# A change to a kernel

A Trainium2 kernel in raw Bass. Each change is traced through the code before it is run; then its result is given, and at the end why.

## The inputs

From the reference program:

~~~python
kernel_name = 'mk_gnn_resnorm_d2_gnn_r8_8c7efd'
~~~

The reference program's inputs, by name, type and shape:

~~~text
x: float32 [6250, 160]
src: int32 [200000]
dst: int32 [200000]
edge_attr_4: float32 [200000, 4]
edge_attr_8: float32 [200000, 8]
node_vec1: float32 [6250, 1]
L0_gnn_W_sc_s: float32 [64, 64]
L0_gnn_W_sc_v: float32 [32, 32]
L0_gnn_W1_s: float32 [64, 64]
L0_gnn_W1_v: float32 [32, 32]
L0_gnn_W2_s: float32 [96, 64]
L0_gnn_W2_v: float32 [96, 32]
L0_gnn_W3: float32 [96, 1]
L0_gnn_fcW1: float32 [8, 64]
L0_gnn_fcW2: float32 [64, 192]
L1_gnn_W1: float32 [64, 64]
L1_gnn_W2: float32 [32, 64]
L1_gnn_W3: float32 [64, 32]
L1_gnn_W4: float32 [32, 32]
L1_gnn_W5: float32 [32, 32]
L1_gnn_Ws: float32 [64, 64]
L1_gnn_Wv: float32 [32, 32]
~~~

## The kernel

This version passes the check below. Parts that the changes do not touch are left out, as marked.

~~~python
from contextlib import ExitStack
import numpy as np
import concourse.bass as bass
from concourse import mybir
ALU = mybir.AluOpType
ACT = mybir.ActivationFunctionType
F32 = mybir.dt.float32
I32 = mybir.dt.int32
AX = mybir.AxisListType
P = 128
NODES, EDGES = 6250, 200000
MUL0, MUL1 = 64, 32
D = MUL0 + 3 * MUL1
NY = 4
RAD, HID = 8, 64
WNUM = 2 * MUL0 + 2 * MUL1
CH = 7
CHUNK = CH * P
NCH = -(-EDGES // CHUNK)
RING = 4
assert NCH % RING == 0
TILES = NCH * CH
EPAD = TILES * P
WIN = P // NY
FRONT = (CH + 1) // 2
SPAN = FRONT * P
G = 7
NT = -(-NODES // P)
NG = NT // G
XT_RING = 3
assert NG * G == NT and NG % XT_RING == 1
LOOPS = NCH // RING
ROW = NY * D
BLOCKS = ROW // P
PIECE = 512
TOTAL_ROWS = (LOOPS - 1) * PIECE
BATCH = 5
EARLY, LATE = 2, (LOOPS - 1) // BATCH - 2
EARLY_NODES = EARLY * BATCH * PIECE // NY
assert TOTAL_ROWS >= (NODES + WIN) * NY
PROD = 2 * D
OUTS = (1 + D, D)
INV3, INV6 = 1 / np.sqrt(3.0), 1 / np.sqrt(6.0)
MIX = 1 / np.sqrt(MUL0 + MUL1)
C1 = np.sqrt(3.0 / (MUL0 + 2 * MUL1))
LIN_S, LIN_V = 1 / np.sqrt(MUL0), 1 / np.sqrt(MUL1)
NEIGHBORS = 10.0
EPS = 1e-5
TURN = 2 * np.pi
TURN_HI = 6.28125
TURN_MID = float(np.float32(TURN - TURN_HI))
TURN_LO = float(TURN - TURN_HI - TURN_MID)
ROUND = 1.5 * 2.0**23
PI_IN = 3.1415925
def load_and_embed(nc, io, keep):
    with ExitStack() as ctx:
        def sb(name, shape, dt=F32):
            return ctx.enter_context(nc.sbuf_tensor(name, shape, dt))
        def sem(name):
            return ctx.enter_context(nc.semaphore(name))
# ... lines 61 to 67 left out
        warm = sb("warm", [P, 1])
        range_rows = sb("range_rows", [NCH // 2, 2, 2], I32)
        least = sb("least", [P, 2, 2 * LOOPS])
        banks = ctx.enter_context(nc.psum_tensor("embed_banks", [P, G, 512], F32))
# ... lines 72 to 92 left out
        def _(sp):
            def load_columns(g):
                h, cols = g % XT_RING, slice(g * (G * P), (g + 1) * (G * P))
                sp.dma_start(xt_a[:, h, :], io["x_t"][0:P, cols]).then_inc(xt_in[h], 16)
                sp.dma_start(xt_b[:, h, :], io["x_t"][P:D, cols]).then_inc(xt_in[h], 16)
            def clear(k):
                rows = keep["total0"][k * (BATCH * PIECE):(k + 1) * (BATCH * PIECE), :]
                sp.dma_start(rows.rearrange("(k p r) f -> p k (r f)", p=P, r=PIECE // P),
                             keep["zeros"][:].unsqueeze(1).broadcast_to([P, BATCH, PIECE // P * D])
                             ).then_inc(keep["early_zeros"], 16)
            sp.dma_start(embed_a[:], io["embed_a"]).then_inc(embed_in, 16)
            sp.dma_start(embed_b[:], io["embed_b"]).then_inc(embed_in, 16)
            load_columns(0)
            sp.dma_start(keep["attr"][:], io["attr"]).then_inc(attr_in, 16)
            load_columns(1)
            load_columns(2)
            for name, place in weights:
                sp.dma_start(place[:], io[name]).then_inc(weights_in, 16)
            for g in range(XT_RING, NG):
                sp.wait_ge(embedded, (g - XT_RING + 1) * G)
                load_columns(g)
            sp.wait_ge(zeros_made, 1)
            clear(0)
            sp.wait_ge(rows_stored, 16 * NG)
            for k in range(1, EARLY):
                clear(k)
        @block.tensor
        def _(pe):
            pe.wait_ge(embed_scaled, 2)
            def embed_group(g, i, h):
                pe.wait_ge(xt_in[h], i * 32 + 32)
                for t in range(G):
                    pe.wait_ge(self_out, g * G + (t + 1))
                    out = banks[:, t, 0:2 * D].rearrange("p (a f) -> p a f", a=2)
                    cols = slice(t * P, t * P + P)
                    pe.matmul(out[:, :, 0:P], xt_a[:, h, cols], embed_a[:], start=True, stop=True)
                    pe.matmul(out[:, :, P:], xt_b[:, h, cols], embed_b[:], start=True, stop=True).then_inc(embedded, 1)
            with pe.Fori(0, NG // XT_RING) as i:
                for h in range(XT_RING):
                    embed_group(i * XT_RING + h, i, h)
            embed_group(NG - 1, NG // XT_RING, 0)
        @block.scalar
        def _(act):
            act.wait_ge(zeros_made, 1)
            nc.scalar.activation(warm[:], keep["zeros"][:, 0:1], ACT.Copy)
            act.wait_ge(attr_in, 16)
            with act.Fori(0, NG) as g:
                for t in range(G):
                    n = g * G + t
                    act.wait_ge(embedded, n + 1)
                    nc.scalar.activation(keep["rows"][:, bass.ds(n, 1), :].rearrange("p t f -> p (t f)"),
                                         banks[:, t, 0:D], ACT.Copy, scale=keep["attr"][:, bass.ds(n, 1)]
                                         ).then_inc(rows_out, 1)
                act.wait_ge(rows_out, g * G + G)
                act.dma_start(keep["src_table"].rearrange("(t p) f -> p t f", p=P)[:, bass.ds(g * G, G), :],
                              keep["rows"][:, bass.ds(g * G, G), :]).then_inc(rows_stored, 16)
            act.wait_ge(rows_stored, 16 * NG)
        @block.vector
        def _(dve):
            nc.vector.memset(keep["zeros"][:], 0.0).then_inc(zeros_made, 1)
            nc.vector.memset(least[:], float(NODES))
            dve.sem_inc(self_out, G)
            dve.wait_ge(embed_in, 32)
            nc.vector.tensor_scalar(embed_a[0:MUL0], embed_a[0:MUL0], float(LIN_S), None, ALU.mult)
            nc.vector.tensor_scalar(embed_a[MUL0:], embed_a[MUL0:], float(LIN_V), None,
                                    ALU.mult).then_inc(embed_scaled, 1)
            nc.vector.tensor_scalar(embed_b[:], embed_b[:], float(LIN_V), None, ALU.mult).then_inc(embed_scaled, 1)
            dve.wait_ge(chunks_in, 16)
            nc.vector.tensor_reduce(range_rows[:, :, 0], dst_chunks[:], AX.X, ALU.min)
            nc.vector.tensor_reduce(range_rows[:, :, 1], dst_chunks[:], AX.X, ALU.max).then_inc(ranges_made, 1)
            dve.wait_ge(attr_in, 16)
            def take_self(groups):
                with dve.Fori(*groups) as g:
                    for t in range(G):
                        n = g * G + t
                        dve.wait_ge(rows_out, n + 1)
                        nc.vector.tensor_scalar(keep["sc"][:, bass.ds(n, 1), :].rearrange("p t f -> p (t f)"),
                                                banks[:, t, D:2 * D], keep["attr"][:, bass.ds(n, 1)], None,
                                                ALU.mult).then_inc(self_out, 1)
            take_self((0, 3))
            dve.wait_ge(ranges_in, 16)
            nc.vector.tensor_copy(keep["first_node"][:], keep["ranges"][:].rearrange("p (c r) -> p c r", r=2)[:, :, 0])
            dve.drain()
            nc.vector.tensor_reduce(least[:, 0, 0:LOOPS], keep["first_node"][:].rearrange("p (l r) -> p l r", r=RING),
                                    AX.X, ALU.min)
            reach, at = 1, 0
            while reach < LOOPS:
                dve.drain()
                nc.vector.tensor_tensor(least[:, 1 - at, 0:LOOPS], least[:, at, 0:LOOPS],
                                        least[:, at, reach:reach + LOOPS], ALU.min)
                reach, at = 2 * reach, 1 - at
            for first, then in ((1 / P, -(P - 1) / (2 * P)), (1.0, ROUND), (1.0, -ROUND)):
                dve.drain()
                nc.vector.tensor_scalar(least[:, at, 0:LOOPS], least[:, at, 0:LOOPS], first, then, ALU.mult, ALU.add)
            dve.drain()
            nc.vector.tensor_copy(keep["ready"][:], least[:, at, 0:LOOPS])
            take_self((3, 5))
            dve.wait_ge(dst_in, 16)
            nc.vector.tensor_copy(keep["dst"][:], dst_int[:])
            dve.wait_ge(weights_in, 16 * len(weights))
            nc.vector.tensor_scalar(keep["fc2"][:], keep["fc2"][:], float(1 / np.sqrt(HID)), None, ALU.mult)
            nc.vector.tensor_tensor(keep["map0"][:], keep["map0"][:],
                                    map0_scale[:].broadcast_to([P, BLOCKS, OUTS[0]]), ALU.mult)
            dve.drain()
            nc.vector.tensor_scalar(keep["map0"][:, :, 0:1], keep["map0"][:, :, 0:1], 0.1, None, ALU.mult)
            take_self((5, NG))
        @block.gpsimd
        def _(pool):
            pool.dma_start(dst_chunks[:], io["dst_chunks"]).then_inc(chunks_in, 16)
            pool.dma_start(keep["src"][:], io["src"]).then_inc(src_in, 16)
            pool.dma_start(dst_int[:], io["dst"]).then_inc(dst_in, 16)
            pool.wait_ge(ranges_made, 1)
            pool.dma_start(keep["range_table"].rearrange("a (p q) -> (a p) q", q=4),
                           range_rows[:].rearrange("p a b -> p (a b)")).then_inc(ranges_stored, 16)
            pool.wait_ge(ranges_stored, 16)
            pool.dma_start(keep["ranges"][:], keep["range_table"].broadcast_to([P, 2 * NCH])).then_inc(ranges_in, 16)
            for part in range(2):
                if part == 0:
                    pool.wait_ge(embedded, 3 * G)
                else:
                    pool.wait_ge(rows_stored, 16 * NG)
                half = slice(part * (TILES // 2), (part + 1) * (TILES // 2))
                pool.dma_start(keep["y"][:, half, :], io["y"][:, half, :]).then_inc(keep["y_in"], 16)
            pool.wait_ge(src_in, 16)
            pool.wait_ge(dst_in, 16)
            pool.wait_ge(ranges_in, 16)
def sum_over_edges(nc, io, keep, layer, result=None):
    weighted = layer == 0
    table = keep["src_table"] if weighted else keep["x1_table"]
    total = keep["total0"] if weighted else keep["total1"]
    width = PROD if weighted else D
    with ExitStack() as ctx:
        def sb(name, shape, dt=F32):
            return ctx.enter_context(nc.sbuf_tensor(f"{name}{layer}", shape, dt))
        def sem(name):
            return ctx.enter_context(nc.semaphore(f"{name}{layer}"))
        def psum(name, shape):
            return ctx.enter_context(nc.psum_tensor(f"{name}{layer}", shape, F32))
# ... lines 231 to 239 left out
        moments = sb("moments", [P, 2])
        norm = sb("norm", [P, 4])
        window = psum("window", [P, 512])
        turn_bank = psum("turn_bank", [P, 512])
        map_bank = psum("map_bank", [P, 512])
        if weighted:
            product = sb("product", [P, 2, CH, PROD])
            radial = sb("radial", [2 * RAD, 2, SPAN])
# ... lines 248 to 259 left out
        chunk_begun = sem("chunk_begun")
        spread_ready = sem("spread_ready")
        window_ready = sem("window_ready")
        window_added = sem("window_added")
        slab_in = sem("slab_in")
        slab_stored = sem("slab_stored")
        all_stored = sem("all_stored")
        late_rows_seen = sem("late_rows_seen")
        totals_complete = sem("totals_complete")
        sums_in = sem("sums_in")
        transposed = sem("transposed")
        turned_out = sem("turned_out")
        mapped = sem("mapped")
        results_out = sem("results_out")
        relus_used = sem("relus_used")
        var_ready = sem("var_ready")
        std_ready = sem("std_ready")
        normed = sem("normed")
        result_stored = sem("result_stored")
        zeros_in_loop = sem("zeros_in_loop")
        next_zeros = sem("next_zeros")
        block = ctx.enter_context(nc.Block())
        node_map = keep["map0"] if weighted else keep["map1"]
        outs = OUTS[layer]
        results = map_bank[:, P:P + outs]
        banks_of = [[0, 1], [4, 5], [6], [2, 3]]
        NB = len(banks_of)
        def node_counter(eng, name):
            counter = eng.alloc_register(f"{name}{layer}")
            eng.reg_mov(counter, 0)
            return counter
        def tile_of(eng, counter):
            return eng.snap(counter, min_val=0, max_val=NT - 1)
        def if_ready(eng, i, counter, work):
            ready = eng.value_load(keep["ready"][0:1, bass.ds(i, 1)])
            tile = tile_of(eng, counter)
            with eng.If(ready > tile):
                work(tile)
                eng.reg_add(counter, counter, 1)
        def if_begun(eng, begun, counter, work):
            first, tile = eng.snap(begun), tile_of(eng, counter)
            with eng.If(first > tile):
                work(tile)
                eng.reg_add(counter, counter, 1)
        def over_rest(eng, counter, *works):
            with eng.Fori(tile_of(eng, counter), NT) as tile:
                for work in works:
                    work(tile)
        def over_chunks(eng, step):
            with eng.Fori(0, NCH // RING - 1) as i:
                for h in range(RING):
                    step(i * RING + h, i, h)
            for h in range(RING):
                step(NCH - RING + h, NCH // RING - 1, h)
        def is_last(c, ahead):
            return isinstance(c, int) and c + ahead >= NCH
        def lap(i, h, ring):
            return i * (RING // ring) + (h // ring + 1)
        def bounds(eng, c, addressed=False):
            known = dict(min_val=0, max_val=NODES - 1) if addressed else {}
            lo = eng.value_load(keep["ranges"][0:1, bass.ds(c * 2, 1)], **known)
            hi = eng.value_load(keep["ranges"][0:1, bass.ds(c * 2 + 1, 1)], **known)
            return lo, hi
        def stage_indices(copy, c, h):
            copy(indices[:, h, :], keep["src"][:, bass.ds(c * CH, CH)]).then_inc(indices_ready, 1)
        @block.gpsimd
        def _(pool):
            def gather(c, h):
                pool.wait_ge(indices_ready, c + 1)
                pool.sem_inc(gathers_begun, 1)
                for k in range(CH):
                    pool.indirect_dma_start(
                        gathered[:, h, k, :], None, table,
                        bass.IndirectOffsetOnAxis(indices[:, h, k:k + 1], axis=0),
                    ).then_inc(rows_in[h], 16)
            for c in range(RING):
                gather(c, c)
            def gather_ahead(c, i, h):
                if is_last(c, RING):
                    return
                if weighted:
                    pool.wait_ge(w_used, (c + 1) * NB)
                else:
                    pool.wait_ge(chunk_begun, c + 2)
                gather(c + RING, h)
            over_chunks(pool, gather_ahead)
        @block.sync
        def _(sp):
            passes = sp.alloc_register(f"sp_passes{layer}")
            sp.reg_mov(passes, 0)
            if weighted:
                sp.wait_ge(keep["early_zeros"], 16 * EARLY)
            sp.dma_start(slab[:], total[0:P, :]).then_inc(slab_stored, 16)
            begun = node_counter(sp, "sp_begun")
            def load_node(tile):
                n = sp.snap(passes)
                sp.wait_ge(slab_stored, n * 16 + 16)
                sp.sem_inc(totals_complete, 1)
                sp.wait_ge(transposed, tile + 1)
                sp.dma_start(sums[:], total[0:NT * P * NY, :].rearrange("(t p d) f -> t p (d f)", p=P, d=NY)[
                    bass.ds(tile, 1)].rearrange("t p f -> p (t f)")).then_inc(sums_in, 16)
            def add_windows(c, early=False):
                lo, hi = bounds(sp, c, addressed=True)
                if early:
                    with sp.If(hi >= EARLY_NODES - WIN):
                        sp.wait_ge(zeros_in_loop, 16 * BATCH * LATE)
                        sp.sem_inc(late_rows_seen, 1)
                with sp.Fori(lo, hi + 1, WIN) as base:
                    n = sp.snap(passes)
                    rows = total[bass.ds(base * NY, P), :]
                    sp.wait_ge(slab_stored, n * 16 + 16)
                    sp.dma_start(slab[:], rows).then_inc(slab_in, 16)
                    sp.wait_ge(window_added, n + 2)
                    sp.dma_start(rows, slab[:]).then_inc(slab_stored, 16)
                    sp.reg_add(passes, passes, 1)
            def loop_step(i, early=False):
                if_ready(sp, i, begun, load_node)
                for h in range(RING):
                    add_windows(i * RING + h, early)
            if weighted:
                with sp.Fori(0, LATE) as i:
                    loop_step(i, early=True)
                sp.wait_ge(zeros_in_loop, 16 * BATCH * LATE)
            with sp.Fori(LATE if weighted else 0, LOOPS) as i:
                loop_step(i)
            over_rest(sp, begun, load_node)
            n = sp.snap(passes)
            sp.wait_ge(slab_stored, n * 16 + 16)
            sp.sem_inc(all_stored, 1)
        @block.tensor
        def _(pe):
            def make_hidden(c, i, h):
                pe.wait_ge(radial_in[h % 2], lap(i, h, 2) * 32)
                if not (isinstance(c, int) and c == 0):
                    pe.wait_ge(hid_active, c)
                pe.matmul(hid_bank[:, 0:SPAN], keep["fc1"][:], radial[:, h % 2, :],
                          start=True, stop=True).then_inc(hid_ready, 1)
# ... lines 397 to 427 left out
            def turn_node(tile):
                pe.wait_ge(sums_in, tile * 16 + 16)
                pe.wait_ge(results_out, tile + 1)
                for k in range(BLOCKS):
                    out = turn_bank[:, k * P:(k + 1) * P] if k < BLOCKS - 1 else map_bank[:, 0:P]
                    mm = pe.transpose(out, sums[:, k * P:(k + 1) * P], keep["identity"][:])
                mm.then_inc(transposed, 1)
            def map_node(tile):
                pe.wait_ge(turned_out, tile + 1)
                for k in range(BLOCKS):
                    mm = pe.matmul(results, turned[:, k * P:(k + 1) * P], node_map[:, k, :],
                                   start=(k == 0), stop=(k == BLOCKS - 1))
                mm.then_inc(mapped, 1)
            begun, done = node_counter(pe, "pe_begun"), node_counter(pe, "pe_done")
            pe.sem_inc(transposed, 1)
            if weighted:
                make_hidden(0, 0, 0)
                make_weights(0)
                make_hidden(1, 0, 1)
            def step(c, i, h):
                if weighted and not is_last(c, 1):
                    make_weights(c + 1)
                if weighted and not is_last(c, 2):
                    make_hidden(c + 2, i, h + 2)
                sum_windows(c, i, h)
                if h == 1:
                    if_ready(pe, i, begun, turn_node)
                if h == 2:
                    if_begun(pe, begun, done, map_node)
# ... lines 457 to 459 left out
        def _(act):
            def turn_out(tile):
                act.wait_ge(transposed, tile + 2)
                nc.scalar.copy(turned[:, 0:512], turn_bank[:])
                nc.scalar.copy(turned[:, 512:], map_bank[:, 0:P]).then_inc(turned_out, 1)
            def take_results(tile):
                act.wait_ge(mapped, tile + 1)
                if weighted:
                    nc.scalar.copy(keep["rows"][:, bass.ds(tile, 1), :].rearrange("p t f -> p (t f)"), results[:, 1:])
                    nc.scalar.copy(keep["angle"][:, bass.ds(tile, 1)], results[:, 0:1]).then_inc(results_out, 1)
                else:
                    act.wait_ge(relus_used, tile + 1)
                    nc.scalar.activation(relus[:], results, ACT.Relu).then_inc(results_out, 1)
            begun, done = node_counter(act, "act_begun"), node_counter(act, "act_done")
            act.sem_inc(results_out, 1)
            if not weighted:
                closed = node_counter(act, "act_closed")
                def close_node(tile):
                    act.wait_ge(var_ready, tile + 1)
                    nc.scalar.activation(norm[:, 1:2], norm[:, 0:1], ACT.Sqrt).then_inc(std_ready, 1)
                    act.wait_ge(normed, tile + 1)
                    act.dma_start(result.rearrange("(t p) f -> p t f", p=P)[:, bass.ds(tile, 1), :],
                                  keep["rows"][:, bass.ds(tile, 1), :]).then_inc(result_stored, 16)
                for c in range(RING):
                    stage_indices(nc.scalar.copy, c, c)
                def stage_ahead(c, i, h):
                    if not is_last(c, RING):
                        act.wait_ge(rows_in[h], lap(i, h, RING) * (16 * CH))
                        stage_indices(nc.scalar.copy, c + RING, h)
                    if h == 1:
                        if_ready(act, i, begun, turn_out)
                    if h == 2:
                        if_begun(act, begun, done, take_results)
                    if h == 3:
                        if_begun(act, begun, closed, close_node)
                over_chunks(act, stage_ahead)
                over_rest(act, begun, turn_out, take_results, close_node)
                act.wait_ge(result_stored, 16 * NT)
                return
            def load_radial(c, h):
                for rows, at, n in ((slice(0, RAD), 0, SPAN), (slice(RAD, 2 * RAD), SPAN, CHUNK - SPAN)):
                    act.dma_start(radial[rows, h % 2, 0:n],
                                  io["radial_t"][:, bass.ds(c * CHUNK + at, n)]).then_inc(radial_in[h % 2], 16)
            act.wait_ge(pad_cleared, 1)
            load_radial(0, 0)
            load_radial(1, 1)
            def activate(c, i, h):
                if not (isinstance(c, int) and c == 0):
                    act.wait_ge(w_ready, c * NB)
                act.wait_ge(hid_ready, c + 1)
                nc.scalar.activation(hidden[:], hid_bank[:, 0:SPAN], ACT.Silu,
                                     scale=float(1 / np.sqrt(RAD))).then_inc(hid_active, 1)
                if not is_last(c, 2):
                    load_radial(c + 2, h)
            def clear(table, at):
                return act.dma_start(table[bass.ds(at, PIECE), :].rearrange("(p r) f -> p (r f)", p=P),
                                     keep["zeros"][:])
            def loop_step(i, late=False):
                for h in range(1, RING + 1):
                    activate(i * RING + h, i, h)
                    if h == 2:
                        clear(keep["total1"], i * PIECE).then_inc(next_zeros, 16)
                    if late:
                        for k in (0, 1) if h == 1 else (h,):
                            clear(total, (i * BATCH + (EARLY * BATCH + k)) * PIECE).then_inc(zeros_in_loop, 16)
                    if h == 3:
                        if_ready(act, i, begun, turn_out)
                    if h == 4:
                        if_begun(act, begun, done, take_results)
            activate(0, 0, 0)
            with act.Fori(0, LATE) as i:
                loop_step(i, late=True)
            with act.Fori(LATE, LOOPS - 1) as i:
                loop_step(i)
            for h in range(1, RING):
                activate(NCH - RING + h, LOOPS - 1, h)
            if_ready(act, LOOPS - 1, begun, turn_out)
            if_begun(act, begun, done, take_results)
            over_rest(act, begun, turn_out, take_results)
            act.wait_ge(next_zeros, 16 * (LOOPS - 1))
        @block.vector
        def _(dve):
            passes = dve.alloc_register(f"dve_passes{layer}")
            dve.reg_mov(passes, 0)
            def weigh(c, i, h):
                slot, half = h % RING, h % 2
                dve.wait_ge(rows_in[slot], lap(i, h, RING) * (16 * CH))
                if not is_last(c, RING):
                    stage_indices(nc.vector.tensor_copy, c + RING, slot)
                for b, tiles in enumerate(banks_of):
                    m, pair = len(tiles), slice(tiles[0], tiles[-1] + 1)
                    dve.wait_ge(w_ready, c * NB + b + 1)
                    w = w_banks[:, b, 0:m * WNUM].rearrange("p (t w) -> p t w", t=m)
                    nc.vector.tensor_tensor(
                        product[:, half, pair, :].rearrange("p t (a f) -> p t a f", a=2)[:, :, :, 0:MUL0],
                        w[:, :, 0:2 * MUL0].rearrange("p t (a f) -> p t a f", a=2),
                        gathered[:, slot, pair, 0:MUL0].unsqueeze(2).broadcast_to([P, m, 2, MUL0]), ALU.mult)
                    for j, k in enumerate(tiles):
                        last = nc.vector.tensor_tensor(
                            product[:, half, k, :].rearrange("p (a f) -> p a f", a=2)[:, :, MUL0:D].rearrange(
                                "p a (c u) -> p a c u", c=3),
                            w[:, j, 2 * MUL0:].rearrange("p (a u) -> p a u", a=2).unsqueeze(2).broadcast_to(
                                [P, 2, 3, MUL1]),
                            gathered[:, slot, k, MUL0:D].rearrange("p (c u) -> p c u", c=3).unsqueeze(1).broadcast_to(
                                [P, 2, 3, MUL1]), ALU.mult)
                    last.then_inc(w_used, 1)
            def make_spread(c):
                dve.drain()
                for k in range(CH):
                    ins = nc.vector.scalar_tensor_tensor(
                        spread[:, k, :].rearrange("p (n d) -> p n d", d=NY),
                        keep["node_of_column"][:].rearrange("p (n d) -> p n d", d=NY),
                        offset[:, k:k + 1],
                        keep["y"][:, bass.ds(c * CH + k, 1), :].broadcast_to([P, WIN, NY]),
                        ALU.is_equal, ALU.mult)
                    if k in (1, CH - 1):
                        ins.then_inc(spread_ready, 1)
            def add_window(n):
                dve.wait_ge(slab_in, n * 16 + 16)
                dve.wait_ge(window_ready, n + 1)
                if not weighted:
                    nc.vector.tensor_tensor(slab[:], window[:, 0:D], slab[:], ALU.add).then_inc(window_added, 1)
                else:
                    nc.vector.scalar_tensor_tensor(slab[:], window[:, 0:D], keep["harmonic_mask"][:, 0:1],
                                                   slab[:], ALU.mult, ALU.add)
                    dve.drain()
                    nc.vector.scalar_tensor_tensor(slab[:], window[:, D:PROD], keep["harmonic_mask"][:, 1:2],
                                                   slab[:], ALU.mult, ALU.add).then_inc(window_added, 1)
                dve.reg_add(passes, passes, 1)
            def sum_windows(c, between):
                nc.vector.tensor_scalar(offset[:], keep["dst"][:, bass.ds(c * CH, CH)],
                                        keep["first_node"][:, bass.ds(c, 1)], None,
                                        ALU.subtract).then_inc(chunk_begun, 1)
                n = dve.snap(passes)
# ... lines 594 to 596 left out
                add_window(n)
                with dve.If(hi - lo >= WIN):
                    with dve.Fori(lo + WIN, hi + 1, WIN):
                        n = dve.snap(passes)
                        nc.vector.tensor_scalar(offset[:], offset[:], float(-WIN), None, ALU.add)
                        make_spread(c)
                        add_window(n)
            if weighted:
                dve.wait_ge(keep["y_in"], 32)
            dve.sem_inc(window_added, 1)
            if weighted:
                nc.vector.memset(radial[:, :, CHUNK - SPAN:], 0.0)
                dve.drain().then_inc(pad_cleared, 1)
                for c in range(RING):
                    stage_indices(nc.vector.tensor_copy, c, c)
                weigh(0, 0, 0)
            def normalise_node(tile):
                row = keep["rows"][:, bass.ds(tile, 1), :].rearrange("p t f -> p (t f)")
                dve.wait_ge(results_out, tile + 2)
                nc.vector.scalar_tensor_tensor(row, row, 2.0, relus[:], ALU.mult, ALU.add).then_inc(relus_used, 1)
                dve.drain()
                nc.vector.bn_stats(stats6[:], row)
                dve.drain()
                nc.vector.bn_aggr(moments[:], stats6[:])
                dve.drain()
                nc.vector.tensor_scalar(norm[:, 0:1], moments[:, 1:2], EPS, None, ALU.add).then_inc(var_ready, 1)
                dve.wait_ge(std_ready, tile + 1)
                nc.vector.reciprocal(norm[:, 2:3], norm[:, 1:2])
                dve.drain()
                nc.vector.scalar_tensor_tensor(norm[:, 3:4], moments[:, 0:1], -1.0, norm[:, 2:3], ALU.mult, ALU.mult)
                dve.drain()
                nc.vector.tensor_scalar(row, row, norm[:, 2:3], norm[:, 3:4], ALU.mult, ALU.add).then_inc(normed, 1)
            def step(c, i, h):
                if weighted and not is_last(c, 1):
                    sum_windows(c, lambda: weigh(c + 1, i, h + 1))
                else:
                    sum_windows(c, lambda: None)
                if not weighted and h == 3:
                    if_ready(dve, i, begun, normalise_node)
            if not weighted:
                begun = node_counter(dve, "dve_begun")
                dve.sem_inc(relus_used, 1)
            over_chunks(dve, step)
            if not weighted:
                over_rest(dve, begun, normalise_node)
def close_layer_0(nc, io, keep):
    with ExitStack() as ctx:
        def sb(name, shape, dt=F32):
            return ctx.enter_context(nc.sbuf_tensor(name, shape, dt))
        def sem(name):
            return ctx.enter_context(nc.semaphore(name))
        x = sb("x_rows", [P, NT, D])
        ang = sb("ang", [P, NT])
        turns = sb("turns", [P, NT])
        below = sb("below", [P, NT])
        angles = sb("angles", [P, 2, NT])
        sines = sb("sines", [P, 2, NT])
        sine_attr = sb("sine_attr", [P, NT])
        stats6 = sb("row_stats6", [P, G, 6])
        stats2 = sb("row_stats2", [P, G, 2])
        stats = sb("row_stats", [P, NT, 2])
        norm = sb("row_norm", [P, 4, NT])
        mid_s = sb("mid_s", [MUL0, ROW])
        mid_v = sb("mid_v", [MUL1, 3, ROW])
        end_s = sb("end_s", [MUL0, MUL0])
        end_v = sb("end_v", [MUL1, MUL1])
        map1_scale = sb("map1_scale", [P, BLOCKS, 4])
        mix_banks = ctx.enter_context(nc.psum_tensor("mix_banks", [P, 2, 512], F32))
        x_in = sem("x_in")
        mids_in = sem("mids_in")
        mixed = sem("mixed")
        angles_ready = sem("angles_ready")
        sines_ready = sem("sines_ready")
        scaled_ready = sem("sine_attr_ready")
        weighted = sem("rows_weighted")
        var_ready = sem("row_var_ready")
        std_ready = sem("row_std_ready")
        shift_ready = sem("shift_ready")
        normed = sem("rows_normed")
        x1_stored = sem("x1_stored")
        block = ctx.enter_context(nc.Block())
        def row(place, n):
            return place[:, bass.ds(n, 1), :].rearrange("p t f -> p (t f)")
        def rows_of(place, g):
            return place[:, bass.ds(g * G, G), :].rearrange("p t f -> p (t f)")
        @block.sync
        def _(sp):
            for at, n in ((0, G), (G, 2 * G), (3 * G, 4 * G)):
                sp.dma_start(x[:, at:at + n, :], io["x"][:, at:at + n, :]).then_inc(x_in, 16)
            for place, name in ((mid_s, "mid_s"), (mid_v, "mid_v"), (end_s, "end_s"), (end_v, "end_v"),
                                (map1_scale, "map1_scale")):
                sp.dma_start(place[:], io[name]).then_inc(mids_in, 16)
            with sp.Fori(0, NG) as g:
                sp.wait_ge(normed, g + 1)
                sp.dma_start(keep["x1_table"].rearrange("(t p) f -> p t f", p=P)[:, bass.ds(g * G, G), :],
                             keep["rows"][:, bass.ds(g * G, G), :]).then_inc(x1_stored, 16)
            sp.wait_ge(x1_stored, 16 * NG)
        @block.tensor
        def _(pe):
            pe.wait_ge(mids_in, 16 * 5)
            for k in range(BLOCKS):
                cols = slice(k * P, (k + 1) * P)
                pe.matmul(mix_banks[:, 0, k * MUL0:(k + 1) * MUL0], mid_s[:, cols], end_s[:], start=True, stop=True)
                for c in range(3):
                    at = (k * 3 + c) * MUL1
                    mm = pe.matmul(mix_banks[:, 1, at:at + MUL1], mid_v[:, c, cols], end_v[:], start=True, stop=True)
            mm.then_inc(mixed, 1)
        @block.scalar
        def _(act):
            act.wait_ge(angles_ready, 1)
            nc.scalar.activation(sines[:], angles[:], ACT.Sin).then_inc(sines_ready, 1)
            nc.scalar.activation(norm[:, 1, 0:1], keep["zeros"][:, 0:1], ACT.Sqrt)
            act.wait_ge(scaled_ready, 1)
            def weigh(g):
                for place, factor in ((keep["rows"], sine_attr[:, :]), (keep["sc"], sines[:, 1, :])):
                    for t in range(G):
                        n = g * G + t
                        ins = nc.scalar.activation(row(place, n), row(place, n), ACT.Copy,
                                                   scale=factor[:, bass.ds(n, 1)])
                    ins.then_inc(weighted, 1)
            def root(g):
                act.wait_ge(var_ready, g + 1)
                at = bass.ds(g * G, G)
                nc.scalar.activation(norm[:, 1, at], norm[:, 0, at], ACT.Sqrt).then_inc(std_ready, 1)
            def normalise(g):
                act.wait_ge(shift_ready, g + 1)
                for t in range(G):
                    n = g * G + t
                    ins = nc.scalar.activation(row(keep["rows"], n), row(keep["rows"], n), ACT.Identity,
                                               bias=norm[:, 3, bass.ds(n, 1)], scale=norm[:, 2, bass.ds(n, 1)])
                ins.then_inc(normed, 1)
            weigh(0)
            with act.Fori(0, NG - 1) as g:
                weigh(g + 1)
                root(g)
                normalise(g)
            root(NG - 1)
            normalise(NG - 1)
        @block.vector
        def _(dve):
            vv = nc.vector
            vv.tensor_tensor(ang[:], keep["angle"][:], keep["attr"][:], ALU.mult)
            dve.drain()
            vv.tensor_scalar(turns[:], ang[:], float(1 / TURN), ROUND, ALU.mult, ALU.add)
            dve.drain()
            vv.tensor_scalar(turns[:], turns[:], -ROUND, None, ALU.add)
            for part in (TURN_HI, TURN_MID, TURN_LO):
                dve.drain()
                vv.scalar_tensor_tensor(ang[:], turns[:], -part, ang[:], ALU.mult, ALU.add)
            dve.drain()
            vv.tensor_scalar(below[:], ang[:], float(np.pi / 2), float(-TURN), ALU.is_gt, ALU.mult)
            vv.tensor_scalar(angles[:, 1, :], ang[:], float(np.pi / 2), None, ALU.add)
            vv.tensor_scalar(angles[:, 0, :], ang[:], PI_IN, -PI_IN, ALU.min, ALU.max)
            dve.drain()
            vv.tensor_tensor(angles[:, 1, :], angles[:, 1, :], below[:], ALU.add)
            dve.drain()
            vv.tensor_scalar(angles[:, 1, :], angles[:, 1, :], PI_IN, -PI_IN, ALU.min,
                             ALU.max).then_inc(angles_ready, 1)
            dve.wait_ge(sines_ready, 1)
            vv.tensor_tensor(sine_attr[:], sines[:, 0, :], keep["attr"][:], ALU.mult).then_inc(scaled_ready, 1)
            dve.wait_ge(x_in, 16 * 3)
            def add(g):
                dve.wait_ge(weighted, g * 2 + 1)
                vv.tensor_tensor(rows_of(keep["rows"], g), rows_of(keep["rows"], g), rows_of(x, g), ALU.add)
                dve.drain()
                dve.wait_ge(weighted, g * 2 + 2)
                vv.tensor_tensor(rows_of(keep["rows"], g), rows_of(keep["rows"], g), rows_of(keep["sc"], g), ALU.add)
            def take_stats(g):
                dve.drain()
                for t in range(G):
                    vv.bn_stats(stats6[:, t, :], row(keep["rows"], g * G + t))
                dve.drain()
                for t in range(G):
                    vv.bn_aggr(stats2[:, t, :], stats6[:, t, :])
                dve.drain()
                at = bass.ds(g * G, G)
                vv.tensor_copy(stats[:, at, :], stats2[:])
                vv.tensor_scalar(norm[:, 0, at], stats2[:, :, 1], EPS, None, ALU.add).then_inc(var_ready, 1)
            def make_shift(g):
                at = bass.ds(g * G, G)
                dve.wait_ge(std_ready, g + 1)
                vv.reciprocal(norm[:, 2, at], norm[:, 1, at])
                dve.drain()
                vv.scalar_tensor_tensor(norm[:, 3, at], stats[:, at, 0], -1.0, norm[:, 2, at],
                                        ALU.mult, ALU.mult).then_inc(shift_ready, 1)
            add(0)
            take_stats(0)
            with dve.Fori(0, NG - 1) as g:
                add(g + 1)
                make_shift(g)
                take_stats(g + 1)
            dve.wait_ge(mixed, 1)
            vv.tensor_tensor(keep["map1"][:, :, 0:MUL0],
                             mix_banks[:, 0, 0:BLOCKS * MUL0].rearrange("p (k f) -> p k f", k=BLOCKS),
                             map1_scale[:, :, 0:1].broadcast_to([P, BLOCKS, MUL0]), ALU.mult)
            vv.tensor_tensor(keep["map1"][:, :, MUL0:].rearrange("p k (c u) -> p k c u", c=3),
                             mix_banks[:, 1, 0:BLOCKS * 3 * MUL1].rearrange("p (k c u) -> p k c u", k=BLOCKS, c=3),
                             map1_scale[:, :, 1:].unsqueeze(3).broadcast_to([P, BLOCKS, 3, MUL1]), ALU.mult)
            make_shift(NG - 1)
def build(nc, io, out):
    with ExitStack() as ctx:
        def sb(name, shape, dt=F32):
            return ctx.enter_context(nc.sbuf_tensor(name, shape, dt))
        keep = {
            "rows": sb("rows", [P, NT, D]),
            "sc": sb("self_rows", [P, NT, D]),
            "angle": sb("angle", [P, NT]),
            "attr": sb("node_attr", [P, NT]),
            "src": sb("edge_src", [P, TILES + CH], I32),
            "dst": sb("edge_dst", [P, TILES]),
            "y": sb("edge_y", [P, TILES, NY]),
            "ranges": sb("ranges", [P, 2 * NCH], I32),
            "first_node": sb("first_node", [P, NCH]),
            "ready": sb("ready", [P, LOOPS], I32),
            "fc1": sb("fc1", [2 * RAD, 2 * HID]),
            "fc2": sb("fc2", [2 * HID, WNUM]),
            "map0": sb("map0", [P, BLOCKS, OUTS[0]]),
            "map1": sb("map1", [P, BLOCKS, OUTS[1]]),
            "node_of_column": sb("node_of_column", [P, P]),
            "identity": sb("identity", [P, P]),
            "harmonic_mask": sb("harmonic_mask", [P, 2]),
            "zeros": sb("zeros", [P, PIECE // P * D]),
            "y_in": ctx.enter_context(nc.semaphore("y_in")),
            "early_zeros": ctx.enter_context(nc.semaphore("early_zeros")),
            "src_table": nc.dram_tensor("src_table", (NT * P, D), F32, kind="Internal").ap(),
            "x1_table": nc.dram_tensor("x1_table", (NT * P, D), F32, kind="Internal").ap(),
            "total0": nc.dram_tensor("total0", (TOTAL_ROWS, D), F32, kind="Internal").ap(),
            "total1": nc.dram_tensor("total1", (TOTAL_ROWS, D), F32, kind="Internal").ap(),
            "range_table": nc.dram_tensor("range_table", (1, 2 * NCH), I32, kind="Internal").ap(),
        }
        load_and_embed(nc, io, keep)
        sum_over_edges(nc, io, keep, 0)
        close_layer_0(nc, io, keep)
        sum_over_edges(nc, io, keep, 1, out)
def kernel(**inputs):
    import numpy as np
    import concourse.bacc as bacc
    from concourse.bass_utils import run_bass_kernel_spmd
    f = {name: np.asarray(a) for name, a in inputs.items()}
    def by_node(a):
        full = np.zeros((NT * P, a.shape[1]), a.dtype)
        full[:NODES] = a
        return np.ascontiguousarray(full.reshape(NT, P, -1).transpose(1, 0, 2))
    def by_edge(a, fill=0):
        full = np.full((EPAD, a.shape[1]), fill, a.dtype)
        full[:EDGES] = a
        return full
    def in_tiles(a):
        return np.ascontiguousarray(a.reshape(TILES, P, -1).transpose(1, 0, 2))
    def by_component(a):
        v = a[:, MUL0:].reshape(len(a), MUL1, 3).transpose(0, 2, 1)
        return np.concatenate([a[:, :MUL0], v.reshape(len(a), 3 * MUL1)], axis=1)
    def scalars(d):
        return slice(d * D, d * D + MUL0)
    def vectors(d, c):
        at = d * D + MUL0 + c * MUL1
        return slice(at, at + MUL1)
    def in_blocks(a):
        return np.ascontiguousarray(a.reshape(BLOCKS, P, -1).transpose(1, 0, 2))
    x, y = by_component(f["x"]), f["edge_attr_4"]
    x_t = np.zeros((D, NT * P), x.dtype)
    x_t[:, :NODES] = x.T
    embed = np.zeros((D, 2, D), x.dtype)
    for a, kind in enumerate(("W1", "W_sc")):
        embed[:MUL0, a, :MUL0] = f[f"L0_gnn_{kind}_s"]
        for c in range(3):
            embed[vectors(0, c), a, vectors(0, c)] = f[f"L0_gnn_{kind}_v"]
    map0 = np.zeros((ROW, OUTS[0]), x.dtype)
    map0_scale = np.full((ROW, 1), MIX / np.sqrt(NEIGHBORS), np.float32)
    mid_s = np.zeros((MUL0, ROW), x.dtype)
    mid_v = np.zeros((MUL1, 3, ROW), x.dtype)
    map1_scale = np.full((ROW, 4), C1 * LIN_V * INV3, np.float32)
    map1_scale[:, 0] = MIX * LIN_S
    map0[scalars(0), 0:1], map0[scalars(0), 1:1 + MUL0] = f["L0_gnn_W3"][:MUL0], f["L0_gnn_W2_s"][:MUL0]
    mid_s[:, scalars(0)] = f["L1_gnn_W1"].T
    for c in range(3):
# ... lines 873 to 883 left out
        for d, comp, sign in ((b, a, 1.0), (a, b, -1.0)):
            mid_v[:, c, vectors(1 + d, comp)] = f["L1_gnn_W5"].T
            map1_scale[vectors(1 + d, comp), 1 + c] = sign * C1 * LIN_V * INV6
    fc1 = np.zeros((2 * RAD, 2 * HID), x.dtype)
    fc1[:RAD, :HID] = fc1[RAD:, HID:] = f["L0_gnn_fcW1"]
    dst = by_edge(f["dst"].astype(np.int32)[:, None], f["dst"][-1])
# ... lines 890 to 914 left out
    io = {name: nc.dram_tensor(f"in_{name}", a.shape, mybir.dt.from_np(a.dtype), kind="ExternalInput").ap()
          for name, a in arrays.items()}
    out = nc.dram_tensor("out_rows", (NT * P, D), F32, kind="ExternalOutput").ap()
    build(nc, io, out)
    run = run_bass_kernel_spmd(nc, [{f"in_{name}": a for name, a in arrays.items()}], core_ids=[0])
    rows = run.results[0]["out_rows"][:NODES]
# ... lines 921 to 923 left out
~~~

## The check

Each version is built for the chip and then run in the instruction-level simulator with its race detector on. The run must end, and the outputs must be finite and agree with the reference within bounds. A version can fail by a data race, a semaphore race, a deadlock, NaN or inf, wrong values, a read of memory that it has not written, or a refusal by the build. The simulator fills memory that was never written with NaN and refuses most reads of bytes that still belong to an earlier tile.

## Change 1, to the kernel above

~~~diff
--- before.py
+++ after.py
@@ -278,6 +278,7 @@
         result_stored = sem("result_stored")
         zeros_in_loop = sem("zeros_in_loop")
         next_zeros = sem("next_zeros")
+        x_in = sem("x_in")
         block = ctx.enter_context(nc.Block())
         node_map = keep["map0"] if weighted else keep["map1"]
         outs = OUTS[layer]
@@ -514,7 +515,10 @@
             def clear(table, at):
                 return act.dma_start(table[bass.ds(at, PIECE), :].rearrange("(p r) f -> p (r f)", p=P),
                                      keep["zeros"][:])
-            def loop_step(i, late=False):
+            def loop_step(i, late=False, group=None):
+                if group is not None:
+                    act.dma_start(keep["x"][:, bass.ds(group * G, G), :],
+                                  io["x"][:, bass.ds(group * G, G), :]).then_inc(x_in, 16)
                 for h in range(1, RING + 1):
                     activate(i * RING + h, i, h)
                     if h == 2:
@@ -529,7 +533,9 @@
             activate(0, 0, 0)
             with act.Fori(0, LATE) as i:
                 loop_step(i, late=True)
-            with act.Fori(LATE, LOOPS - 1) as i:
+            with act.Fori(LATE, LATE + NG) as i:
+                loop_step(i, group=i - LATE)
+            with act.Fori(LATE + NG, LOOPS - 1) as i:
                 loop_step(i)
             for h in range(1, RING):
                 activate(NCH - RING + h, LOOPS - 1, h)
@@ -537,6 +543,7 @@
             if_begun(act, begun, done, take_results)
             over_rest(act, begun, turn_out, take_results)
             act.wait_ge(next_zeros, 16 * (LOOPS - 1))
+            act.wait_ge(x_in, 16 * NG)
         @block.vector
         def _(dve):
             passes = dve.alloc_register(f"dve_passes{layer}")
@@ -645,7 +652,7 @@
             return ctx.enter_context(nc.sbuf_tensor(name, shape, dt))
         def sem(name):
             return ctx.enter_context(nc.semaphore(name))
-        x = sb("x_rows", [P, NT, D])
+        x = keep["x"]
         ang = sb("ang", [P, NT])
         turns = sb("turns", [P, NT])
         below = sb("below", [P, NT])
@@ -662,13 +669,10 @@
         end_v = sb("end_v", [MUL1, MUL1])
         map1_scale = sb("map1_scale", [P, BLOCKS, 4])
         mix_banks = ctx.enter_context(nc.psum_tensor("mix_banks", [P, 2, 512], F32))
-        x_in = sem("x_in")
         mids_in = sem("mids_in")
         mixed = sem("mixed")
         angles_ready = sem("angles_ready")
         sines_ready = sem("sines_ready")
-        scaled_ready = sem("sine_attr_ready")
-        weighted = sem("rows_weighted")
         var_ready = sem("row_var_ready")
         std_ready = sem("row_std_ready")
         shift_ready = sem("shift_ready")
@@ -681,8 +685,6 @@
             return place[:, bass.ds(g * G, G), :].rearrange("p t f -> p (t f)")
         @block.sync
         def _(sp):
-            for at, n in ((0, G), (G, 2 * G), (3 * G, 4 * G)):
-                sp.dma_start(x[:, at:at + n, :], io["x"][:, at:at + n, :]).then_inc(x_in, 16)
             for place, name in ((mid_s, "mid_s"), (mid_v, "mid_v"), (end_s, "end_s"), (end_v, "end_v"),
                                 (map1_scale, "map1_scale")):
                 sp.dma_start(place[:], io[name]).then_inc(mids_in, 16)
@@ -706,14 +708,6 @@
             act.wait_ge(angles_ready, 1)
             nc.scalar.activation(sines[:], angles[:], ACT.Sin).then_inc(sines_ready, 1)
             nc.scalar.activation(norm[:, 1, 0:1], keep["zeros"][:, 0:1], ACT.Sqrt)
-            act.wait_ge(scaled_ready, 1)
-            def weigh(g):
-                for place, factor in ((keep["rows"], sine_attr[:, :]), (keep["sc"], sines[:, 1, :])):
-                    for t in range(G):
-                        n = g * G + t
-                        ins = nc.scalar.activation(row(place, n), row(place, n), ACT.Copy,
-                                                   scale=factor[:, bass.ds(n, 1)])
-                    ins.then_inc(weighted, 1)
             def root(g):
                 act.wait_ge(var_ready, g + 1)
                 at = bass.ds(g * G, G)
@@ -725,13 +719,9 @@
                     ins = nc.scalar.activation(row(keep["rows"], n), row(keep["rows"], n), ACT.Identity,
                                                bias=norm[:, 3, bass.ds(n, 1)], scale=norm[:, 2, bass.ds(n, 1)])
                 ins.then_inc(normed, 1)
-            weigh(0)
-            with act.Fori(0, NG - 1) as g:
-                weigh(g + 1)
+            with act.Fori(0, NG) as g:
                 root(g)
                 normalise(g)
-            root(NG - 1)
-            normalise(NG - 1)
         @block.vector
         def _(dve):
             vv = nc.vector
@@ -753,16 +743,16 @@
             vv.tensor_scalar(angles[:, 1, :], angles[:, 1, :], PI_IN, -PI_IN, ALU.min,
                              ALU.max).then_inc(angles_ready, 1)
             dve.wait_ge(sines_ready, 1)
-            vv.tensor_tensor(sine_attr[:], sines[:, 0, :], keep["attr"][:], ALU.mult).then_inc(scaled_ready, 1)
-            dve.wait_ge(x_in, 16 * 3)
+            vv.tensor_tensor(sine_attr[:], sines[:, 0, :], keep["attr"][:], ALU.mult)
+            dve.drain()
             def add(g):
-                dve.wait_ge(weighted, g * 2 + 1)
-                vv.tensor_tensor(rows_of(keep["rows"], g), rows_of(keep["rows"], g), rows_of(x, g), ALU.add)
-                dve.drain()
-                dve.wait_ge(weighted, g * 2 + 2)
-                vv.tensor_tensor(rows_of(keep["rows"], g), rows_of(keep["rows"], g), rows_of(keep["sc"], g), ALU.add)
+                for part, factor, rest in ((keep["rows"], sine_attr[:, :], x), (keep["sc"], sines[:, 1, :], keep["rows"])):
+                    for t in range(G):
+                        n = g * G + t
+                        vv.scalar_tensor_tensor(row(keep["rows"], n), row(part, n), factor[:, bass.ds(n, 1)],
+                                                row(rest, n), ALU.mult, ALU.add)
+                    dve.drain()
             def take_stats(g):
-                dve.drain()
                 for t in range(G):
                     vv.bn_stats(stats6[:, t, :], row(keep["rows"], g * G + t))
                 dve.drain()
@@ -800,6 +790,7 @@
         keep = {
             "rows": sb("rows", [P, NT, D]),
             "sc": sb("self_rows", [P, NT, D]),
+            "x": sb("x_rows", [P, NT, D]),
             "angle": sb("angle", [P, NT]),
             "attr": sb("node_attr", [P, NT]),
             "src": sb("edge_src", [P, TILES + CH], I32),
~~~

### Trace

1. The hunks, in order.
 - A semaphore `x_in` is added in `sum_over_edges`, named `x_in0` and `x_in1`.
 - ACT's `loop_step` gains `group`: a DMA of seven node tiles from `io["x"]` into `keep["x"]`, incrementing `x_in`.
 - `Fori(LATE, LOOPS - 1)` is split into `Fori(LATE, LATE + NG)` with groups, then the rest.
 - `act.wait_ge(x_in, 16 * NG)` is added at the end of ACT's weighted path.
 - In `close_layer_0`, `x = keep["x"]`; semaphores `x_in`, `scaled_ready` and `weighted` go, with the SP loads of x.
 - ACT's `weigh` and its wait on `scaled_ready` go; the loop becomes `Fori(0, NG)` of `root`, `normalise`.
 - DVE: a drain follows `sine_attr`; the wait on x goes; `add` becomes fourteen `scalar_tensor_tensor` and two drains; `take_stats` loses its first drain.
 - `keep` gains `"x"`, [128, 49, 160] fp32.

2. Constants. CHUNK = 896, so NCH = ceil(200000/896) = 224 and LOOPS = 56. LATE = 55 // 5 - 2 = 9. NT = 49, G = 7, NG = 7. The ACT loops now run i = 0..8, 9..15 and 16..54. Together they still give 0..54 once each, so `clear(keep["total1"], i * PIECE)` still runs 55 times, matching `next_zeros` at 16 * 55. The `late` clears still run for nine trips only, matching `zeros_in_loop` at 16 * 5 * 9. The counters `begun` and `done` are registers, which carry across the split.

3. Indices of the new DMA. At i = 9, group = 0 and tiles 0..6 move; at i = 12, group 3, tiles 21..27; at i = 15, group 6, tiles 42..48. All 49 tiles are written, disjointly. `io["x"]` was sliced as `[:, at:at + n, :]` with the same three axes, so the shapes agree. Each partition's run is 7 * 160 * 4 = 4480 contiguous bytes, fp32 to fp32 without a cast, which is legal on the ACT queue. Subtraction in register expressions already appears in `hi - lo >= WIN`.

4. Does DVE read x before it lands? The old `dve.wait_ge(x_in, 16 * 3)` is gone. Seven DMAs add 16 each, giving 112, and ACT waits for `16 * NG` = 112. Can that total be met early by a different set of increments? No: only all seven full increments reach 112, and the Trainium skill's DMA page says the full increment means the data landed. The wait stands inside ACT's block of layer 0, and DVE's read stands in the later block of `close_layer_0`. ACT cannot leave the first block before the wait. The handover between blocks is the one by which `keep["rows"]`, written by ACT, and `keep["angle"]` already reach this function. The write therefore precedes the read provided a block's end joins the engines, on which `keep["rows"]` and `keep["angle"]` rest here too.

5. Is the wait reached in layer 1, where no x DMA is issued? The not-weighted branch returns after `act.wait_ge(result_stored, 16 * NT)`, before `load_radial` and the new wait. `x_in1` is simply unused, so there is no hang.

6. Space. `keep["x"]` costs 49 * 160 * 4 = 31360 bytes in every phase. The `keep` total: rows, sc and x 94080; src 6300; dst 6272; y 25088; ranges 1792; first_node 896; ready 224; angle and attr 392; fc1 512; fc2 768; map0 3220; map1 3200; node_of_column and identity 1024; mask 8; zeros 2560. The sum is 146336. Layer 0 adds product 17920 and radial 4096; gathered at 4 * 7 * 160 * 4 = 17920, spread 3584, sums and turned 2560 each, hidden 2048 and slab 640 are inferred from their use, as their declarations are left out. That is about 51.4 KB, in all near 198 KB against about 208 KiB (about 212,800 bytes). Some 15 KB stays free on this estimate. In `close_layer_0` the sum hardly changes, since x only moved.

7. Names. "x_rows" is now allocated once, in `build`. `scaled_ready` and the local `weighted` have no remaining uses in `close_layer_0`: ACT's wait, `weigh` and the DVE waits all went. `sine_attr` is still allocated.

8. The `add` arithmetic. First pass: rows = rows * sine_attr[n] + x. Second pass: rows = sc * sines[:, 1, n] + rows. The old sequence scaled rows by `sine_attr` and sc by `sines[:, 1, :]`, then added x and sc, so the result is the same. The operands are [128, 160] rows and a [128, 1] fp32 pointer scalar; dynamic pointer scalars on DVE are already used in `take_self`. All SBUF inputs start at partition 0, so the quadrant hazard of the Trainium skill's VectorE page does not arise.

9. Does a DVE read go stale? The VectorE page says a same-engine read-after-write is not safe by itself, and a stale per-partition scalar is its example. `sine_attr` is followed by `dve.drain()` before `add(0)`. `sines` comes from ACT behind `dve.wait_ge(sines_ready, 1)`. The first pass's rows are drained before the second pass reads them, since the drain sits inside the `part` loop. The second pass is drained too, and that drain stands in for the one removed from `take_stats`. In the loop, `make_shift(g)` lies between `add(g + 1)` and `take_stats(g + 1)` and writes only norm. Hence `bn_stats` reads settled rows.

10. Did the removed drain also protect something else? `make_shift(g)` reads `stats[:, at, 0]`, written by the `tensor_copy` closing `take_stats(g)`; `add(g + 1)` drains twice between them, and `make_shift` drains after the reciprocal. For group 6, after the loop, that last drain covers it. `stats6` and `stats2` are rewritten only after drains.

11. ACT and DVE on rows. `normalise(0)` writes tiles 0..6 while DVE may be in `add(1)` or `add(2)`, tiles 7..20: disjoint. `normalise(g)` waits `shift_ready >= g + 1`, which follows `add(g)` and its `bn_stats`. ACT no longer touches rows earlier, so there is no pairing left for `weighted` to guard.

12. Handshake by hand. DVE: add(0), take_stats(0) gives var_ready 1. ACT: root(0) gives std_ready 1, then waits for shift_ready 1. DVE: add(1) needs nothing from ACT; make_shift(0) finds std_ready 1 and gives shift_ready 1; take_stats(1) gives var_ready 2. A middle trip, g = 3: root(3) waits for var_ready 4, given by take_stats(3) in the previous DVE trip. Last: take_stats(6) gives 7, root(6) gives std_ready 7, and make_shift(6) gives shift_ready 7. `normed` reaches 7 for SP. No cycle.

13. The warming Sqrt writes `norm[:, 1, 0:1]`, and `root(0)` overwrites it on the same engine without `weigh(0)` between. Could the order reverse? The Trainium skill states ACT's queue is strict FIFO, and `root(0)` waits for var_ready, which follows the long DVE `add(0)`. Both writes are ACT's, and DVE reads only after std_ready, so the later value stands.

14. Weighing. The riskiest new access is DVE's read of `x` in `add` with no local wait; `act.wait_ge(x_in, 16 * NG)` at the end of layer 0's ACT block closes it. The next is rows in `bn_stats`, closed by the drain inside `add`. What remains is the unseen scratch in the space estimate and the builder's treatment of four dynamic operands in one instruction, which ACT's `normalise` already has. The forecast is a pass.

Verdict before the run: it passes the check (chance of passing: 88 in 100).

### Result

The version failed with a data race.

~~~text
RaceCondition: Single-core race (core 0)
WRITE(row_norm) without proper synchronization with prior op WRITE(row_norm) which is Activation instruction #1034, but this WRITE is only synchronized with Activation instructions through #1033.
Prior Instruction I-3858 : ACT Activation out=[dt.float32@row_norm_set+49:[[196, 128], [1, 1]]] in=[dt.float32@zeros_set:[[640, 128], [1, 1]], 0, 1, 0] func=ActivationFunctionType.Sqrt 
Current Instruction I-3879 : ACT Activation out=[dt.float32@row_norm_set:R[Activation_tmp_3877][[196, 128], [1, 7]]] in=[dt.float32@row_norm_set:R[Activation_tmp_3871][[196, 128], [1, 7]], 0, 1, 0] func=ActivationFunctionType.Sqrt  update:S[row_std_ready]++1
~~~

## Trying a fix

The message names two ACT Sqrt writes to `row_norm`. The prior, Activation #1034, is the warming Sqrt: offset 49 is `norm[:, 1, 0:1]`, since NT = 49. The current one, I-3879, is `root(0)`, seven columns wide, over the same column. ACT is ordered only through #1033, which fits the Sin: it raises `sines_ready`, DVE waits and later raises `var_ready`, and `root(0)` waits on that. The warming Sqrt follows the Sin and raises nothing. Formerly `weigh(0)` came next, and its `weighted` increments reached DVE before `var_ready`, covering the warming write; removing `weigh` cut that. Step 13 accepted queue order instead. A repair that keeps both writes must order them or separate their bytes. The result is never read, so a column of its own suffices, as `warm` has in `load_and_embed`, without another wait.

~~~diff
--- before.py
+++ after.py
@@ -669,4 +669,5 @@
         end_v = sb("end_v", [MUL1, MUL1])
         map1_scale = sb("map1_scale", [P, BLOCKS, 4])
+        row_warm = sb("row_warm", [P, 1])
         mix_banks = ctx.enter_context(nc.psum_tensor("mix_banks", [P, 2, 512], F32))
         mids_in = sem("mids_in")
@@ -708,5 +709,5 @@
             act.wait_ge(angles_ready, 1)
             nc.scalar.activation(sines[:], angles[:], ACT.Sin).then_inc(sines_ready, 1)
-            nc.scalar.activation(norm[:, 1, 0:1], keep["zeros"][:, 0:1], ACT.Sqrt)
+            nc.scalar.activation(row_warm[:], keep["zeros"][:, 0:1], ACT.Sqrt)
             def root(g):
                 act.wait_ge(var_ready, g + 1)
~~~

No other instruction of `close_layer_0` touches `row_warm`, so the warming write overlaps nothing, and `root` alone writes `norm[:, 1, :]`. Later `normed` increments on ACT cover that write before the block ends. The cost is four bytes per partition, and no count changes. The remaining risk is a race hidden behind this one, in the new `add` or in the handover of `keep["x"]`; the drains and the wait on `x_in` appear to cover both, so a pass is likely. Chance of passing: 89 in 100.

The patched version passed the check.

The pass confirms that keeping the warming Sqrt off `norm` removes the reported race, and that no second fault shows in this check; the patched version was not run on a chip. The patch cures the overlap itself, adds no wait, and keeps the whole change at the price of one small column. Another place to mend is an increment on the warming Sqrt that ACT awaits before `root(0)`.

## Why change 1 failed

The rule, from the message, is that two overlapping writes on ACT need synchronization: an awaited completion signal or, as on DVE in this kernel, a drain. Before the change, DVE awaited `weighted`, raised after the Sqrt, in `add(0)`. Chip harm is unclear: ScalarE's queue is strict FIFO, and the DVE work of `add(0)` and `take_stats(0)` lies between the two writes; a zero that landed last all the same would make the reciprocal infinite.

The trace in hindsight. Step 13 reached the exact pair and closed it wrongly: "the Trainium skill states ACT's queue is strict FIFO, and `root(0)` waits for var_ready, which follows the long DVE `add(0)`". Queue order was taken for completion, and elapsed time for order. Tracing `var_ready` back to the last ACT increment before it would have settled the question.

Step 11 is also false where it says there is "no pairing left for `weighted` to guard": that semaphore was the only completion proof covering the Sqrt before `root(0)`. Its `add(1)` is wrong too, though harmless: `normalise(0)` waits for the `shift_ready` of `make_shift(0)`, which follows `add(1)`, so DVE is past `add(1)` by then. Step 7 counted the removed waits as name cleanup only. Step 14 then ranked the read of `x` as riskiest and left this pair out.

The `keep` sum in step 6 and the handshake in step 12 recount correctly; the layer 0 items listed in step 6 come to 51328 bytes, which is 51.3 KB and not 51.4, and the total near 198 KB stands.

To carry over. When a removed block carried increments, take every earlier instruction on that engine whose completion they proved, and check that each later read or overwrite of its output, and each later overwrite of its inputs, still waits, directly or through another engine's signal, on a signal raised by it or by a later compute instruction of that engine, or follows a drain of that engine. A wait that traces back to the instruction before it proves nothing about it.
